# A change to a kernel

A Trainium2 kernel in raw Bass. Each change is traced through the code before it is run; then its result is given, and at the end why.

## The inputs

From the reference program:

~~~python
kernel_name = 'mk_xattn_ffn_d1_seqx_r4_925c16'
~~~

The reference program's inputs, by name, type and shape:

~~~text
x: float32 [32, 128, 1024]
ctx_1024: float32 [32, 128, 256]
L0_xattn_Wq: float32 [128, 128]
L0_xattn_Wk: float32 [128, 128]
L0_xattn_Wv: float32 [128, 128]
L0_xattn_Wskip: float32 [128, 128]
L0_ffn_qweight: int32 [512, 1024]
L0_ffn_scales: float32 [1024, 1]
L0_ffn_zeros: float32 [1024, 1]
L0_ffn_bias: float32 [1024]
~~~

## The kernel

This version passes the check below. Parts that the changes do not touch are left out, as marked.

~~~python
import numpy as np
import concourse.bass as bass
from concourse import mybir
from contextlib import ExitStack
F32 = mybir.dt.float32
F32R = mybir.dt.float32r
F16 = mybir.dt.float16
I32 = mybir.dt.int32
ALU = mybir.AluOpType
ACT = mybir.ActivationFunctionType
AX = mybir.AxisListType
def xattn_ffn_program(nc, x, ctx_in, wq, wk, wv, wskip, qweight, scales, zeros, bias, out):
    B, C, N = x.shape
    M = ctx_in.shape[2]
    OUT = qweight.shape[1]
    P = nc.NUM_PARTITIONS
    HALF = 512
    HALVES = N // HALF
    NT = N // P
    MT = M // P
    CHUNKS = 4
    TPC = NT // CHUNKS
    KT = N // P
    QT = qweight.shape[0] // P
    ZT = OUT // P
    EPS = 1e-5
    XN_SCALE = 1024.0
    P_SCALE = 2.0 ** 14
    V_TOP = 2.0 ** 15
    TINY = 1e-10
    SM_SCALE = 1.0 / float(np.sqrt(np.float32(C)))
    ZP_TERM, BIAS_IN, SEEDS = 8, 10, 11
    ROUND = float(2 ** 23)
    es = ExitStack()
    with es:
        def sb(name, shape, dt=F32):
            return es.enter_context(nc.sbuf_tensor("sb_" + name, shape, dt))
        def pb(name, shape, dt=F32):
            return es.enter_context(nc.psum_tensor("ps_" + name, shape, dt))
        def sem(name):
            return es.enter_context(nc.semaphore("s_" + name))
# ... lines 42 to 44 left out
        KEY, VAL, SKIP = range(3)
        proj = sb("proj", [C, 3, C])
# ... lines 47 to 51 left out
        nib_sb = sb("nib", [P, 2, OUT], I32)
        wf = sb("wf", [P, KT, OUT], F16)
        scale_row = sb("scale_row", [P, OUT])
        zp_sb = sb("zp", [P, 15, ZT])
        zp_small = sb("zp_small", [P, ZT], mybir.dt.uint32)
        seed_src = sb("seed_src", [P, ZT, 4, 32])
        seed_row = sb("seed_row", [P, OUT], F32R)
        seed_l = sb("seed_l", [P, 2, P], F32R)
        rs3 = sb("rs3", [P, 2, 2], F32R)
        x_sb = sb("x", [P, 4, N])
        ctx_sb = sb("ctx", [P, 2, M])
# ... lines 63 to 67 left out
        k_hi, k_lo = (sb(n, [P, 2, M], F32R) for n in ("k_hi", "k_lo"))
# ... lines 69 to 87 left out
        ps_o = [pb(f"o{k}", [P, HALF]) for k in range(HALVES)]
        ps_kv = pb("kv", [P, 2 * M])
        ps_y = [pb(f"y{k}", [P, HALF]) for k in range(HALVES)]
        ps_m = pb("m", [P, HALF])
        x_loaded, ctx_loaded, stored = sems("x_loaded", 4), sems("ctx_loaded", 2), sems("stored", 2)
        wkq_loaded, wvs_loaded = sem("wkq_loaded"), sem("wvs_loaded")
        q_loaded, row_loaded, zs_loaded = sems("q_loaded", QT), sem("row_loaded"), sem("zs_loaded")
        ident_made, ident_zero = sem("ident_made"), sem("ident_zero")
        w_step, w_scaled, proj_done, proj_kept = sem("w_step"), sem("w_scaled"), sem("proj_done"), sem("proj_kept")
        key_done, key_kept, k0_done, xchi0_done, xclo0_done = (sem(n) for n in ("key", "key_kept", "k0", "xchi0", "xclo0"))
        khi_done, klo_done = sem("khi"), sem("klo")
        nib_done, wf_done, zp_step = sem("nib_done"), sem("wf_done"), sem("zp_step")
        src_done, rows_turned, rows_done, seed_made = sem("src"), sem("rows_turned"), sem("rows"), sem("seed_made")
        st1_done, mv1_done, ve1_done, rstd1_done = (sem(n) for n in ("st1", "mv1", "ve1", "rstd1"))
        xc_done, xchi_done, xclo_done = (sem(n) for n in ("xc", "xchi", "xclo"))
        amax_done, kv_done, t_step, kvhi_done, kvlo_done = (sem(n) for n in ("amax", "kv", "t_step", "kvhi", "kvlo"))
        scores_done, max_done, exp_done = sems("scores", CHUNKS), sems("max", CHUNKS), sems("exp", CHUNKS)
# ... lines 105 to 112 left out
        def ran(b, back=0):
            return 0 <= b - back < B
        def nth(k, slots, per=16):
            return (k // slots + 1) * per
        def run_steps(step):
            for t in range(-2, B + 3):
                step(t)
        block = es.enter_context(nc.Block())
        @block.sync
        def _(sp):
# ... lines 123 to 179 left out
                    turn_probs(b, 1)
                if ran(a):
                    turn_xn(a)
            run_steps(step)
            for par in range(2):
                sp.wait_ge(stored[par], 32 * (B // 2))
        @block.gpsimd
        def _(pool):
# ... lines 188 to 192 left out
                               base=0, pattern=[[-1, P]], channel_multiplier=1).then_inc(ident_made, 1)
            pool.wait_ge(ident_made, 2)
            pool.memset(seed_l[:, :, :].bitcast(F32), 0.0).then_inc(seed_made, 1)
            pool.wait_ge(seed_made, 1)
            for k in (2, 3):
                pool.memset(seed_l[32 * k:32 * k + 1, :, :].bitcast(F32), 1.0).then_inc(seed_made, 1)
            pool.wait_ge(seed_made, 3)
            def write_out(c, h):
# ... lines 201 to 206 left out
            def normalise(b, j):
                pool.wait_ge(rsum_done[j], b + 1)
                for t in range(TPC):
                    last = pool.tensor_scalar(prob[:, j, t, :], prob[:, j, t, :], rsum[:, j, t:t + 1], P_SCALE,
                                              ALU.mult, ALU.mult)
                last.then_inc(norm_done[j], 1)
            def inverse_std1(m):
                pool.wait_ge(ve1_done, m + 1)
                if ran(m, 2):
                    pool.wait_ge(kvlo_done, m - 1)
                pool.tensor_tensor(rstd1[:, m % 2:m % 2 + 1], ve1[:, :], neg_half[:, :],
                                   ALU.pow).then_inc(rstd1_done, 1)
            def centred_lo(n, h):
                if h == 0:
                    pool.wait_ge(xchi_done, n)
                cols = slice(h * HALF, (h + 1) * HALF)
                last = pool.tensor_tensor(xc_lo[:, n % 3, cols], xc[:, cols], xc_hi[:, n % 3, cols].bitcast(F32),
                                          ALU.subtract)
                if h == HALVES - 1:
                    last.then_inc(xclo_done, 1)
            def inverse_std2(a):
                pool.wait_ge(ve2_done, a + 1)
                if ran(a, 1):
                    pool.wait_ge(xn_done, a)
                pool.tensor_tensor(rstd2[:, :], ve2[:, :], neg_half[:, :], ALU.pow).then_inc(rstd2_done, 1)
                pool.wait_ge(rstd2_done, a + 1)
                pool.tensor_scalar(nb2[:, :], mv2[:, 0:1], rstd2[:, :], -1.0, ALU.mult,
                                   ALU.mult).then_inc(nb2_done, 1)
            def split_row_sum(a):
                par = a % 2
                pool.wait_ge(xn_done, a + 1)
                if ran(a, 2):
                    pool.wait_ge(rs_loaded[par], nth(a - 2, 2, 48))
                pool.tensor_copy(rs3[:, par, 0:1], rs2[:, :]).then_inc(rshi_done, 1)
                pool.wait_ge(rshi_done, a + 1)
                pool.tensor_tensor(rs3[:, par, 1:2], rs2[:, :], rs3[:, par, 0:1].bitcast(F32),
                                   ALU.subtract).then_inc(rs3_done, 1)
            def xn_low(a):
                pool.wait_ge(xnhi_done, a + 1)
                for k in (0, KT // 2):
                    last = pool.tensor_tensor(xn_lo[:, k:k + KT // 2, :], xn[:, k:k + KT // 2, :],
                                              xn_hi[:, k:k + KT // 2, :], ALU.subtract)
                last.then_inc(xnlo_done, 1)
            def step(t):
                m, n, b, a, c = t + 2, t + 1, t, t - 1, t - 3
                if ran(c):
                    write_out(c, 0)
                    write_out(c, 1)
                if ran(b):
                    normalise(b, 0)
                if ran(m):
                    inverse_std1(m)
                if ran(n) and n > 0:
                    centred_lo(n, 0)
                if ran(b):
                    normalise(b, 1)
                    normalise(b, 2)
                if ran(n) and n > 0:
                    centred_lo(n, 1)
                if ran(a):
                    inverse_std2(a)
                if ran(b):
                    normalise(b, 3)
                if ran(a):
                    split_row_sum(a)
                    xn_low(a)
            run_steps(step)
        @block.scalar
        def _(act):
            for dst, src in ((wk_sb, wk), (wq_sb, wq)):
                act.dma_start(dst[:, :], src).then_inc(wkq_loaded, 16)
            for k, src in ((0, zeros), (1, scales), (BIAS_IN, bias)):
                act.dma_start(zp_sb[:, k, :], src.rearrange("a (p t) -> (a p) t", t=ZT)).then_inc(zs_loaded, 16)
            def keep_projections():
                act.wait_ge(proj_done, 2)
                for k in (VAL, SKIP):
                    act.activation(proj[:, k, :], ps_m[:, (k - VAL) * C:(k - VAL + 1) * C], ACT.Copy,
                                   scale=(1.0, -1.0)[k - VAL]).then_inc(proj_kept, 1)
            def centre(n):
                act.wait_ge(mv1_done, n + 1)
                if ran(n, 1):
                    act.wait_ge(xclo_done, n)
                act.activation(xc[:, :], x_sb[:, n % 4, :], ACT.Identity, bias=mv1[:, 0:1],
                               scale=-1.0).then_inc(xc_done, 1)
            def centred_hi(n):
                act.wait_ge(xc_done, n + 1)
                if ran(n, 3):
                    act.wait_ge(attn_done[1], n - 2)
                act.activation(xc_hi[:, n % 3, :], xc[:, :], ACT.Copy).then_inc(xchi_done, 1)
            def first_centred_hi(h):
                cols = slice(h * HALF, (h + 1) * HALF)
                act.wait_ge(xc_done, 1)
                act.activation(xc_hi[:, 0, cols], xc[:, cols], ACT.Copy).then_inc(xchi0_done, 1)
            def keys_hi(n):
                if n == 0:
                    act.wait_ge(k0_done, 1)
                    act.wait_ge(rstd1_done, 1)
                    act.activation(k_hi[:, 0, :], ps_o[1][:, 0:M], ACT.Copy,
                                   scale=rstd1[:, 0:1]).then_inc(khi_done, 1)
                    return
                act.wait_ge(kv_done, n + 1)
                act.wait_ge(rstd1_done, n + 1)
                if ran(n, 2):
                    act.wait_ge(scores_done[3], n - 1)
                act.activation(k_hi[:, n % 2, :], ps_kv[:, 0:M], ACT.Copy,
                               scale=rstd1[:, n % 2:n % 2 + 1]).then_inc(khi_done, 1)
            def values_hi(n):
                act.wait_ge(t_step, 4 * (n + 1))
                act.wait_ge(kv_done, n + 1)
                if ran(n, 3):
                    act.wait_ge(attn_done[1], n - 2)
                act.activation(wsk_hi[:, n % 3, :], proj[:, SKIP, :], ACT.Copy, scale=sk_scale[:, :])
                act.activation(v_hi[:, n % 3, :], ps_kv[:, M:2 * M], ACT.Copy,
                               scale=v_scale[:, :]).then_inc(kvhi_done, 1)
            def exps(b, j):
                act.wait_ge(max_done[j], b + 1)
                if ran(b, 1):
                    act.wait_ge(plo_done[j // 2], b)
                for t in range(TPC):
                    done = act.activation(prob[:, j, t, :], ps_e[j % 2][:, t, :], ACT.Exp,
                                          bias=neg_max[:, j, t:t + 1], accum_out=esum[:, j, t:t + 1])
                done.then_inc(exp_done[j], 1)
            def probs_hi(b, h):
                act.wait_ge(norm_done[2 * h], b + 1)
                act.wait_ge(norm_done[2 * h + 1], b + 1)
                if ran(b, 1):
                    act.wait_ge(pt_loaded[h], 32 * b)
                act.activation(p_hi[:, h, :, :].rearrange("n k (t m) -> n k t m", m=P),
                               prob[:, 2 * h:2 * h + 2, :, :].rearrange("n j t (k m) -> n k (j t) m", m=P),
                               ACT.Copy).then_inc(phi_done[h], 1)
            def apply_norm2(a):
                act.wait_ge(nb2_done, a + 1)
                if ran(a, 1):
                    act.wait_ge(xnlo_done, a)
                    act.wait_ge(rs3_done, a)
                act.activation(xn[:, :, :].rearrange("c (t e) r -> c t e r", e=2),
                               x1[:, a % 3, :].rearrange("c (t r e) -> c t e r", e=2, r=P),
                               ACT.Identity, bias=nb2[:, :], scale=rstd2[:, :],
                               accum_out=rs2[:, :]).then_inc(xn_done, 1)
            def xn_high(a):
                act.wait_ge(xn_done, a + 1)
                if ran(a, 1):
                    act.wait_ge(xnt_loaded[(a - 1) % 2], nth(a - 1, 2, 32))
                act.activation(xn_hi[:, :, :], xn[:, :, :], ACT.Copy).then_inc(xnhi_done, 1)
            def unpack(k):
                act.wait_ge(nib_done, k + 1)
                act.activation(wf[:, 2 * k, :], nib_sb[:, k % 2, :], ACT.Copy, scale=1.0 / XN_SCALE)
                act.activation(wf[:, 2 * k + 1, :], q_sb[:, k, :], ACT.Copy,
                               scale=1.0 / XN_SCALE).then_inc(wf_done, 1)
            def step(t):
                n, b, a = t + 1, t, t - 1
                if n == 0:
                    centre(0)
                    first_centred_hi(0)
                    keys_hi(0)
                    first_centred_hi(1)
                    keep_projections()
                    values_hi(0)
                elif ran(n):
                    centre(n)
                if ran(b):
                    exps(b, 0)
                if t == 2:
                    unpack(3)
                if ran(n) and n > 0:
                    keys_hi(n)
                    values_hi(n)
                    centred_hi(n)
                if ran(b):
                    exps(b, 1)
                if t in (0, 1):
                    unpack(2 * t)
                if ran(b):
                    exps(b, 2)
                    probs_hi(b, 0)
                    exps(b, 3)
                if ran(a):
                    apply_norm2(a)
                if ran(b):
                    probs_hi(b, 1)
                if ran(a):
                    xn_high(a)
                if t == 0:
                    unpack(1)
            run_steps(step)
        @block.vector
        def _(dve):
            def scale_weights():
                dve.wait_ge(wvs_loaded, 32)
                dve.tensor_reduce(wsum[:, :], wv_sb[:, :], AX.X, ALU.add,
# ... lines 397 to 405 left out
            def stats1(m, h):
                if h == 0:
                    dve.wait_ge(x_loaded[m % 4], nth(m, 4))
                last = dve.bn_stats(st1[:, h, :], x_sb[:, m % 4, h * HALF:(h + 1) * HALF])
                if h == HALVES - 1:
                    last.then_inc(st1_done, 1)
            def aggregate1(m):
                dve.wait_ge(st1_done, m + 1)
                if ran(m, 1):
                    dve.wait_ge(xc_done, m)
                dve.bn_aggr(mv1[:, :], st1[:, :, :]).then_inc(mv1_done, 1)
            def variance1(m):
                dve.wait_ge(mv1_done, m + 1)
                if ran(m, 1):
                    dve.wait_ge(rstd1_done, m)
                dve.tensor_scalar(ve1[:, :], mv1[:, 1:2], EPS, 1.0, ALU.add, ALU.mult).then_inc(ve1_done, 1)
            def context_max(m):
                dve.wait_ge(ctx_loaded[m % 2], nth(m, 2))
                if ran(m, 2):
                    dve.wait_ge(kv_done, m - 1)
                dve.tensor_reduce(amax[:, m % 2:m % 2 + 1], ctx_sb[:, m % 2, :], AX.X, ALU.max,
                                  apply_absolute_value=True).then_inc(amax_done, 1)
# ... lines 428 to 439 left out
            def keep_key():
                dve.wait_ge(key_done, 1)
                dve.tensor_scalar(proj[:, KEY, :], ps_o[0][:, 0:C], -SM_SCALE, None, ALU.mult).then_inc(key_kept, 1)
            def first_centred_lo(h):
                cols = slice(h * HALF, (h + 1) * HALF)
                dve.wait_ge(xchi0_done, h + 1)
                done = dve.tensor_tensor(xc_lo[:, 0, cols], xc[:, cols], xc_hi[:, 0, cols].bitcast(F32), ALU.subtract)
                done.then_inc((xclo0_done, xclo_done)[h], 1)
            def keys_lo(n):
                src = ps_kv if n else ps_o[1]
                dve.wait_ge(khi_done, n + 1)
                dve.scalar_tensor_tensor(k_lo[:, n % 2, :], src[:, 0:M], rstd1[:, n % 2:n % 2 + 1],
                                         k_hi[:, n % 2, :].bitcast(F32), ALU.mult, ALU.subtract).then_inc(klo_done, 1)
            def values_lo(n):
                dve.wait_ge(kvhi_done, n + 1)
                dve.scalar_tensor_tensor(wsk_lo[:, n % 3, :], proj[:, SKIP, :], sk_scale[:, :],
                                         wsk_hi[:, n % 3, :].bitcast(F32), ALU.mult, ALU.subtract)
                dve.scalar_tensor_tensor(v_lo[:, n % 3, :], ps_kv[:, M:2 * M], v_scale[:, :],
                                         v_hi[:, n % 3, :], ALU.mult, ALU.subtract).then_inc(kvlo_done, 1)
            def row_max(b, j):
                dve.wait_ge(scores_done[j], b + 1)
                dve.tensor_reduce(neg_max[:, j, :], ps_e[j % 2][:, :, :], AX.X, ALU.max,
                                  negate=True).then_inc(max_done[j], 1)
            def invert(b, j):
                dve.wait_ge(exp_done[j], b + 1)
                dve.reciprocal(rsum[:, j, :], esum[:, j, :]).then_inc(rsum_done[j], 1)
            def probs_lo(b, h):
                dve.wait_ge(phi_done[h], b + 1)
                dve.tensor_tensor(p_lo[:, h, :, :].rearrange("n k (t m) -> n k t m", m=P),
                                  prob[:, 2 * h:2 * h + 2, :, :].rearrange("n j t (k m) -> n k (j t) m", m=P),
                                  p_hi[:, h, :, :].rearrange("n k (t m) -> n k t m", m=P),
                                  ALU.subtract).then_inc(plo_done[h], 1)
            def residual(a, h):
                cols = slice(h * HALF, (h + 1) * HALF)
                dve.wait_ge(attn_done[h], a + 1)
                if ran(a, 3) and h == 0:
                    dve.wait_ge(out_done[1], a - 2)
                dve.scalar_tensor_tensor(x1[:, a % 3, cols], ps_o[h][:, :], o_scale[:, a % 3:a % 3 + 1],
                                         x_sb[:, a % 4, cols], ALU.mult, ALU.add).then_inc(x1_done[h], 1)
            def stats2(a, h):
                dve.wait_ge(x1_done[h], a + 1)
                last = dve.bn_stats(st2[:, h, :], x1[:, a % 3, h * HALF:(h + 1) * HALF])
                if h == HALVES - 1:
                    last.then_inc(st2_done, 1)
# ... lines 484 to 491 left out
            def scale_product(q, h):
                dve.wait_ge(y_done[h], q + 1)
                if ran(q, 1):
                    dve.wait_ge(out_done[h], q)
                elif h == 0:
                    dve.wait_ge(row_loaded, 16)
                dve.tensor_tensor(prod[:, h, :], ps_y[h][:, :], scale_row[:, h * HALF:(h + 1) * HALF],
                                  ALU.mult).then_inc(prod_done[h], 1)
            def nibbles(k):
                dve.wait_ge(q_loaded[k], 16)
                if k >= 2:
                    dve.wait_ge(wf_done, k - 1)
                dve.tensor_scalar(nib_sb[:, k % 2, :], q_sb[:, k, :], 15, None, ALU.bitwise_and)
                dve.tensor_scalar(q_sb[:, k, :], q_sb[:, k, :], 4, 15, ALU.logical_shift_right,
                                  ALU.bitwise_and).then_inc(nib_done, 1)
            zp_count = [0]
            def link(ins):
                zp_count[0] += 1
                ins.then_inc(zp_step, 1)
                dve.wait_ge(zp_step, zp_count[0])
            def cut(hi, lo, v):
                link(dve.tensor_scalar(hi.bitcast(I32), v.bitcast(I32), -4096, None, ALU.bitwise_and))
                link(dve.tensor_tensor(lo, v, hi, ALU.subtract))
            z, s, recip, quot, qh, ql, sh, sl, rem, tmp = (zp_sb[:, k, :] for k in range(10))
            def zero_point_quotient():
                dve.wait_ge(zs_loaded, 48)
                link(dve.reciprocal(recip, s))
                link(dve.tensor_tensor(quot, z, recip, ALU.mult))
                cut(qh, ql, quot)
                cut(sh, sl, s)
                for n, (u, v) in enumerate(((qh, sh), (qh, sl), (ql, sh), (ql, sl))):
                    link(dve.tensor_tensor(tmp, u, v, ALU.mult))
                    link(dve.tensor_tensor(rem, z if n == 0 else rem, tmp, ALU.subtract))
                link(dve.tensor_tensor(tmp, rem, recip, ALU.mult))
                link(dve.tensor_tensor(quot, quot, tmp, ALU.add))
            def zero_point_factor():
                link(dve.scalar_tensor_tensor(qh, quot, -1.0, quot, ALU.mult, ALU.max))
                link(dve.tensor_scalar(zp_small[:, :], qh, ROUND, None, ALU.is_lt))
                link(dve.tensor_scalar(qh, qh, ROUND, ROUND, ALU.add, ALU.subtract))
                link(dve.tensor_scalar(ql, quot, 0.0, 2.0, ALU.is_ge, ALU.mult))
                link(dve.tensor_scalar(ql, ql, 1.0, None, ALU.subtract))
                link(dve.tensor_tensor(qh, qh, ql, ALU.mult))
                link(dve.copy_predicated(quot, zp_small[:, :], qh))
                link(dve.tensor_scalar(zp_sb[:, ZP_TERM, :], quot, -1.0 / XN_SCALE, None, ALU.mult))
            def seed_sources():
                zs, bs, zh, zl, bh, bl = (zp_sb[:, k, :] for k in (ZP_TERM, BIAS_IN, SEEDS, SEEDS + 1, SEEDS + 2,
                                                                   SEEDS + 3))
                cut(zh, zl, zs)
                link(dve.tensor_tensor(bs, bs, recip, ALU.mult))
                cut(bh, bl, bs)
                for k in range(4):
                    last = dve.tensor_copy(seed_src[:, :, k, :],
                                           zp_sb[:, SEEDS + k, :].unsqueeze(2).broadcast_to((P, ZT, 32)))
                last.then_inc(src_done, 1)
            def seed_rows():
                dve.wait_ge(rows_turned, 2)
                row = seed_row[:, :].rearrange("m (p t) -> m t p", t=ZT)
                for h in range(HALVES):
                    dve.tensor_copy(row[:, 4 * h:4 * h + 4, :],
                                    ps_y[h][:, :].rearrange("m (t p) -> m t p", p=P)).then_inc(rows_done, 1)
            def step(t):
                m, n, b, a, q, c = t + 2, t + 1, t, t - 1, t - 2, t - 3
                if ran(c):
                    scale_product(c, 1)
                if t == -2:
                    stats1(0, 0)
                    stats1(0, 1)
                    aggregate1(0)
                    variance1(0)
                    keep_key()
                    context_max(0)
                    scale_weights()
                    first_centred_lo(0)
                    keys_lo(0)
                    first_centred_lo(1)
                if t == -1:
                    stats1(1, 0)
                    stats1(1, 1)
                    aggregate1(1)
                    variance1(1)
                    context_max(1)
                    value_scale(0)
                    values_lo(0)
                if ran(b):
                    row_max(b, 0)
                if ran(n) and n > 0:
                    value_scale(n)
                if ran(m) and t >= 0:
                    stats1(m, 0)
                    stats1(m, 1)
                    aggregate1(m)
                if ran(b):
                    invert(b, 0)
                if ran(m) and t >= 0:
                    variance1(m)
                if ran(a):
                    residual(a, 0)
# ... lines 589 to 592 left out
                    stats2(a, 0)
                if ran(b):
                    invert(b, 1)
                if ran(n) and n > 0:
                    keys_lo(n)
                    values_lo(n)
                if t in (0, 1):
                    nibbles(2 * t)
                if t == 2:
                    seed_rows()
                if ran(b):
                    invert(b, 2)
                if ran(a):
# ... lines 606 to 611 left out
                if ran(b):
                    invert(b, 3)
                    probs_lo(b, 0)
                if ran(m) and t >= 0:
                    context_max(m)
                if t in (0, 1):
                    nibbles(2 * t + 1)
                if ran(q):
                    scale_product(q, 0)
                if ran(b):
                    probs_lo(b, 1)
                if t == 0:
                    zero_point_quotient()
                if t == 1:
                    zero_point_factor()
                    seed_sources()
            run_steps(step)
        @block.tensor
        def _(pe):
            HI_LO = ((0, 0), (0, 1), (1, 0))
# ... lines 632 to 649 left out
            def scores(b, j):
                if j >= 2:
                    pe.wait_ge(exp_done[j - 2], b + 1)
                elif ran(b, 1):
                    pe.wait_ge(exp_done[j + 2], b)
                for t in range(TPC):
                    cols = slice((j * TPC + t) * P, (j * TPC + t + 1) * P)
                    for i, (s, m) in enumerate(HI_LO):
                        last = pe.matmul(ps_e[j % 2][:, t, :], xc_p[s][:, b % 3, cols], k_p[m][:, b % 2, :],
                                         start=i == 0, stop=i == 2)
                last.then_inc(scores_done[j], 1)
            def keys_values(n):
                pe.wait_ge(ctx_loaded[n % 2], nth(n, 2))
                pe.wait_ge(amax_done, n + 1)
                if ran(n, 1):
                    pe.wait_ge(kvlo_done, n)
                pe.matmul(ps_m[:, HALF - 1:HALF], ones[:, :], amax[:, n % 2:n % 2 + 1], start=True, stop=True)
                if n > 0:
                    pe.matmul(ps_kv[:, 0:M], proj[:, KEY, :], ctx_sb[:, n % 2, :], start=True, stop=True)
                for t in range(MT):
                    last = pe.matmul(ps_kv[:, M + t * P:M + (t + 1) * P], ctx_sb[:, n % 2, t * P:(t + 1) * P],
                                     proj[:, VAL, :], start=True, stop=True)
                last.then_inc(kv_done, 1)
            def skip_attend(a, h):
                cols = slice(h * HALF, (h + 1) * HALF)
                if ran(a, 1):
                    pe.wait_ge(x1_done[h], a)
# ... lines 677 to 684 left out
            def ffn(q, h):
# ... lines 686 to 699 left out
                    pe.wait_ge(rs_loaded[par], nth(q, 2, 48))
                pe.matmul(ps_y[h][:, :], seed_l[:, par, :], seed_row[:, h * HALF:(h + 1) * HALF],
                          start=False, stop=True).then_inc(y_done[h], 1)
            def step(t):
                n, b, a, q = t + 1, t, t - 1, t - 2
                if ran(b):
                    pe.wait_ge(klo_done, b + 1)
                    if b == 0:
                        pe.wait_ge(xclo0_done, 1)
                    else:
                        pe.wait_ge(xclo_done, b + 1)
                    scores(b, 0)
                if t == -1:
                    pe.wait_ge(proj_kept, 2)
                if ran(n):
                    keys_values(n)
                if ran(a):
                    skip_attend(a, 0)
                if ran(b):
                    scores(b, 1)
                    if b == 0:
                        pe.wait_ge(xclo_done, 1)
                    scores(b, 2)
                if t == 2:
                    turn_seed_rows(0)
                    turn_seed_rows(1)
                if ran(a):
                    skip_attend(a, 1)
                if ran(b):
                    scores(b, 3)
                if ran(q):
                    ffn(q, 0)
                    ffn(q, 1)
            run_steps(step)
_INS = ["x", "ctx_1024", "L0_xattn_Wq", "L0_xattn_Wk", "L0_xattn_Wv", "L0_xattn_Wskip",
        "L0_ffn_qweight", "L0_ffn_scales", "L0_ffn_zeros", "L0_ffn_bias"]
def kernel(**inputs):
# ... lines 737 to 740 left out
    for name in _INS:
# ... lines 742 to 745 left out
        args.append(nc.dram_tensor(f"in_{name}_dram", a.shape, mybir.dt.from_np(a.dtype), kind="ExternalInput").ap())
    shape = inputs["x"].shape
    out = nc.dram_tensor("out_dram", shape, mybir.dt.float32, kind="ExternalOutput").ap()
# ... lines 749 to 752 left out
~~~

## The check

Each version is built for the chip and then run in the instruction-level simulator with its race detector on. The run must end, and the outputs must be finite and agree with the reference within bounds. A version can fail by a data race, a semaphore race, a deadlock, NaN or inf, wrong values, a read of memory that it has not written, or a refusal by the build. The simulator fills memory that was never written with NaN and refuses most reads of bytes that still belong to an earlier tile.

## Change 1, to the kernel above

~~~diff
--- before.py
+++ after.py
@@ -29,7 +29,7 @@
     V_TOP = 2.0 ** 15
     TINY = 1e-10
     SM_SCALE = 1.0 / float(np.sqrt(np.float32(C)))
-    ZP_TERM, BIAS_IN, SEEDS = 8, 10, 11
+    ZERO, SCALE, RECIP, QUOT, SPLIT, PRODS, REM, TMP, WORK, TERMS, SEEDS = 0, 1, 2, 3, 4, 8, 12, 13, 14, 16, 18
     ROUND = float(2 ** 23)
     es = ExitStack()
     with es:
@@ -52,8 +52,8 @@
         nib_sb = sb("nib", [P, 2, OUT], I32)
         wf = sb("wf", [P, KT, OUT], F16)
         scale_row = sb("scale_row", [P, OUT])
-        zp_sb = sb("zp", [P, 15, ZT])
-        zp_small = sb("zp_small", [P, ZT], mybir.dt.uint32)
+        zp_sb = sb("zp", [P, 22, ZT])
+        bias_sb = sb("bias", [P, ZT])
         seed_src = sb("seed_src", [P, ZT, 4, 32])
         seed_row = sb("seed_row", [P, OUT], F32R)
         seed_l = sb("seed_l", [P, 2, P], F32R)
@@ -95,6 +95,7 @@
         ident_made, ident_zero = sem("ident_made"), sem("ident_zero")
         w_step, w_scaled, proj_done, proj_kept = sem("w_step"), sem("w_scaled"), sem("proj_done"), sem("proj_kept")
         key_done, key_kept, k0_done, xchi0_done, xclo0_done = (sem(n) for n in ("key", "key_kept", "k0", "xchi0", "xclo0"))
+        k1_done, recip_done = sem("k1"), sem("recip")
         khi_done, klo_done = sem("khi"), sem("klo")
         nib_done, wf_done, zp_step = sem("nib_done"), sem("wf_done"), sem("zp_step")
         src_done, rows_turned, rows_done, seed_made = sem("src"), sem("rows_turned"), sem("rows"), sem("seed_made")
@@ -114,8 +115,8 @@
             return 0 <= b - back < B
         def nth(k, slots, per=16):
             return (k // slots + 1) * per
-        def run_steps(step):
-            for t in range(-2, B + 3):
+        def run_steps(step, first):
+            for t in range(first, B + 3):
                 step(t)
         block = es.enter_context(nc.Block())
         @block.sync
@@ -180,7 +181,7 @@
                     turn_probs(b, 1)
                 if ran(a):
                     turn_xn(a)
-            run_steps(step)
+            run_steps(step, -1)
             for par in range(2):
                 sp.wait_ge(stored[par], 32 * (B // 2))
         @block.gpsimd
@@ -193,7 +194,9 @@
                                base=0, pattern=[[-1, P]], channel_multiplier=1).then_inc(ident_made, 1)
             pool.wait_ge(ident_made, 2)
             pool.memset(seed_l[:, :, :].bitcast(F32), 0.0).then_inc(seed_made, 1)
+            pool.memset(seed_src[:, :, :, :], 0.0).then_inc(zp_step, 1)
             pool.wait_ge(seed_made, 1)
+            pool.wait_ge(zp_step, 1)
             for k in (2, 3):
                 pool.memset(seed_l[32 * k:32 * k + 1, :, :].bitcast(F32), 1.0).then_inc(seed_made, 1)
             pool.wait_ge(seed_made, 3)
@@ -247,6 +250,74 @@
                     last = pool.tensor_tensor(xn_lo[:, k:k + KT // 2, :], xn[:, k:k + KT // 2, :],
                                               xn_hi[:, k:k + KT // 2, :], ALU.subtract)
                 last.then_inc(xnlo_done, 1)
+            zp_count = [1]
+            def link(ins):
+                zp_count[0] += 1
+                ins.then_inc(zp_step, 1)
+                pool.wait_ge(zp_step, zp_count[0])
+            def zp(k, n=1):
+                return zp_sb[:, k:k + n, :]
+            def split(hi, lo, v, tmp):
+                link(pool.tensor_scalar(tmp, v, 4097.0, None, ALU.mult))
+                link(pool.tensor_tensor(hi, tmp, v, ALU.subtract))
+                link(pool.tensor_tensor(hi, tmp, hi, ALU.subtract))
+                link(pool.tensor_tensor(lo, v, hi, ALU.subtract))
+            def zero_point_quotient():
+                pool.wait_ge(zs_loaded, 48)
+                split(zp(SPLIT + 2), zp(SPLIT + 3), zp(SCALE), zp(TMP))
+                pool.wait_ge(recip_done, 1)
+                link(pool.tensor_tensor(zp(QUOT), zp(ZERO), zp(RECIP), ALU.mult))
+                split(zp(SPLIT), zp(SPLIT + 1), zp(QUOT), zp(TMP))
+                link(pool.tensor_tensor(zp(PRODS, 4).rearrange("p (u v) t -> p u v t", v=2),
+                                        zp(SPLIT, 2).unsqueeze(2).broadcast_to((P, 2, 2, ZT)),
+                                        zp(SPLIT + 2, 2).unsqueeze(1).broadcast_to((P, 2, 2, ZT)), ALU.mult))
+                for k in range(4):
+                    link(pool.tensor_tensor(zp(REM), zp(REM if k else ZERO), zp(PRODS + k), ALU.subtract))
+                link(pool.tensor_tensor(zp(TMP), zp(REM), zp(RECIP), ALU.mult))
+                link(pool.tensor_tensor(zp(QUOT), zp(QUOT), zp(TMP), ALU.add))
+            def zero_point_rounding():
+                size, sign, small = zp(WORK), zp(WORK + 1), zp(TMP)
+                link(pool.tensor_scalar(sign, zp(QUOT), 0.0, 2.0, ALU.is_ge, ALU.mult))
+                link(pool.tensor_scalar(sign, sign, 1.0, None, ALU.subtract))
+                link(pool.tensor_tensor(size, zp(QUOT), sign, ALU.mult))
+                link(pool.tensor_scalar(small, size, ROUND, None, ALU.is_lt))
+                link(pool.tensor_scalar(size, size, ROUND, None, ALU.add))
+                link(pool.tensor_scalar(size, size, ROUND, None, ALU.subtract))
+                link(pool.tensor_tensor(size, size, sign, ALU.mult))
+                link(pool.tensor_tensor(size, size, zp(QUOT), ALU.subtract))
+                link(pool.tensor_tensor(size, size, small, ALU.mult))
+                link(pool.tensor_tensor(zp(QUOT), zp(QUOT), size, ALU.add))
+            def seed_sources():
+                link(pool.tensor_scalar(zp(TERMS), zp(QUOT), -1.0 / XN_SCALE, None, ALU.mult))
+                link(pool.tensor_tensor(zp(TERMS + 1), bias_sb[:, :].unsqueeze(1), zp(RECIP), ALU.mult))
+                terms = zp_sb[:, SEEDS:SEEDS + 4, :].rearrange("p (v s) t -> p v s t", s=2)
+                split(terms[:, :, 0, :], terms[:, :, 1, :], zp(TERMS, 2), zp(WORK, 2))
+                pool.tensor_copy(seed_src[:, :, :, 0:2],
+                                 zp(SEEDS, 4).rearrange("p k t -> p t k").unsqueeze(3)
+                                 .broadcast_to((P, ZT, 4, 2))).then_inc(src_done, 1)
+            def run_in():
+                inverse_std1(0)
+                zero_point_quotient()
+                inverse_std1(1)
+                normalise(0, 0)
+                normalise(0, 1)
+                centred_lo(1, 0)
+                normalise(0, 2)
+                centred_lo(1, 1)
+                normalise(0, 3)
+                zero_point_rounding()
+                inverse_std1(2)
+                normalise(1, 0)
+                centred_lo(2, 0)
+                normalise(1, 1)
+                centred_lo(2, 1)
+                inverse_std1(3)
+                normalise(1, 2)
+                normalise(1, 3)
+                seed_sources()
+                inverse_std2(0)
+                split_row_sum(0)
+                xn_low(0)
             def step(t):
                 m, n, b, a, c = t + 2, t + 1, t, t - 1, t - 3
                 if ran(c):
@@ -256,12 +327,12 @@
                     normalise(b, 0)
                 if ran(m):
                     inverse_std1(m)
-                if ran(n) and n > 0:
+                if ran(n):
                     centred_lo(n, 0)
                 if ran(b):
                     normalise(b, 1)
                     normalise(b, 2)
-                if ran(n) and n > 0:
+                if ran(n):
                     centred_lo(n, 1)
                 if ran(a):
                     inverse_std2(a)
@@ -270,13 +341,14 @@
                 if ran(a):
                     split_row_sum(a)
                     xn_low(a)
-            run_steps(step)
+            run_in()
+            run_steps(step, 2)
         @block.scalar
         def _(act):
             for dst, src in ((wk_sb, wk), (wq_sb, wq)):
                 act.dma_start(dst[:, :], src).then_inc(wkq_loaded, 16)
-            for k, src in ((0, zeros), (1, scales), (BIAS_IN, bias)):
-                act.dma_start(zp_sb[:, k, :], src.rearrange("a (p t) -> (a p) t", t=ZT)).then_inc(zs_loaded, 16)
+            for dst, src in ((zp_sb[:, ZERO, :], zeros), (zp_sb[:, SCALE, :], scales), (bias_sb[:, :], bias)):
+                act.dma_start(dst, src.rearrange("a (p t) -> (a p) t", t=ZT)).then_inc(zs_loaded, 16)
             def keep_projections():
                 act.wait_ge(proj_done, 2)
                 for k in (VAL, SKIP):
@@ -304,11 +376,14 @@
                     act.activation(k_hi[:, 0, :], ps_o[1][:, 0:M], ACT.Copy,
                                    scale=rstd1[:, 0:1]).then_inc(khi_done, 1)
                     return
-                act.wait_ge(kv_done, n + 1)
+                if n == 1:
+                    act.wait_ge(k1_done, 1)
+                else:
+                    act.wait_ge(kv_done, n + 1)
                 act.wait_ge(rstd1_done, n + 1)
                 if ran(n, 2):
                     act.wait_ge(scores_done[3], n - 1)
-                act.activation(k_hi[:, n % 2, :], ps_kv[:, 0:M], ACT.Copy,
+                act.activation(k_hi[:, n % 2, :], (ps_y[0] if n == 1 else ps_kv)[:, 0:M], ACT.Copy,
                                scale=rstd1[:, n % 2:n % 2 + 1]).then_inc(khi_done, 1)
             def values_hi(n):
                 act.wait_ge(t_step, 4 * (n + 1))
@@ -353,42 +428,65 @@
                 act.activation(wf[:, 2 * k, :], nib_sb[:, k % 2, :], ACT.Copy, scale=1.0 / XN_SCALE)
                 act.activation(wf[:, 2 * k + 1, :], q_sb[:, k, :], ACT.Copy,
                                scale=1.0 / XN_SCALE).then_inc(wf_done, 1)
+            def run_in():
+                centre(0)
+                first_centred_hi(0)
+                keys_hi(0)
+                first_centred_hi(1)
+                keep_projections()
+                centre(1)
+                exps(0, 0)
+                exps(0, 1)
+                centred_hi(1)
+                exps(0, 2)
+                probs_hi(0, 0)
+                exps(0, 3)
+                keys_hi(1)
+                values_hi(0)
+                probs_hi(0, 1)
+                centre(2)
+                exps(1, 0)
+                centred_hi(2)
+                exps(1, 1)
+                values_hi(1)
+                unpack(0)
+                exps(1, 2)
+                probs_hi(1, 0)
+                exps(1, 3)
+                unpack(1)
+                keys_hi(2)
+                values_hi(2)
+                probs_hi(1, 1)
+                apply_norm2(0)
+                xn_high(0)
             def step(t):
                 n, b, a = t + 1, t, t - 1
-                if n == 0:
-                    centre(0)
-                    first_centred_hi(0)
-                    keys_hi(0)
-                    first_centred_hi(1)
-                    keep_projections()
-                    values_hi(0)
-                elif ran(n):
+                if ran(n):
                     centre(n)
                 if ran(b):
                     exps(b, 0)
-                if t == 2:
-                    unpack(3)
-                if ran(n) and n > 0:
+                if ran(n):
                     keys_hi(n)
                     values_hi(n)
                     centred_hi(n)
                 if ran(b):
                     exps(b, 1)
-                if t in (0, 1):
-                    unpack(2 * t)
+                if t == 2:
+                    unpack(2)
                 if ran(b):
                     exps(b, 2)
                     probs_hi(b, 0)
                     exps(b, 3)
+                if t == 2:
+                    unpack(3)
                 if ran(a):
                     apply_norm2(a)
                 if ran(b):
                     probs_hi(b, 1)
                 if ran(a):
                     xn_high(a)
-                if t == 0:
-                    unpack(1)
-            run_steps(step)
+            run_in()
+            run_steps(step, 2)
         @block.vector
         def _(dve):
             def scale_weights():
@@ -446,7 +544,9 @@
                 done = dve.tensor_tensor(xc_lo[:, 0, cols], xc[:, cols], xc_hi[:, 0, cols].bitcast(F32), ALU.subtract)
                 done.then_inc((xclo0_done, xclo_done)[h], 1)
             def keys_lo(n):
-                src = ps_kv if n else ps_o[1]
+                src = (ps_o[1], ps_y[0], ps_kv)[min(n, 2)]
+                if n == 2:
+                    dve.wait_ge(kvhi_done, 3)
                 dve.wait_ge(khi_done, n + 1)
                 dve.scalar_tensor_tensor(k_lo[:, n % 2, :], src[:, 0:M], rstd1[:, n % 2:n % 2 + 1],
                                          k_hi[:, n % 2, :].bitcast(F32), ALU.mult, ALU.subtract).then_inc(klo_done, 1)
@@ -504,85 +604,93 @@
                 dve.tensor_scalar(nib_sb[:, k % 2, :], q_sb[:, k, :], 15, None, ALU.bitwise_and)
                 dve.tensor_scalar(q_sb[:, k, :], q_sb[:, k, :], 4, 15, ALU.logical_shift_right,
                                   ALU.bitwise_and).then_inc(nib_done, 1)
-            zp_count = [0]
-            def link(ins):
-                zp_count[0] += 1
-                ins.then_inc(zp_step, 1)
-                dve.wait_ge(zp_step, zp_count[0])
-            def cut(hi, lo, v):
-                link(dve.tensor_scalar(hi.bitcast(I32), v.bitcast(I32), -4096, None, ALU.bitwise_and))
-                link(dve.tensor_tensor(lo, v, hi, ALU.subtract))
-            z, s, recip, quot, qh, ql, sh, sl, rem, tmp = (zp_sb[:, k, :] for k in range(10))
-            def zero_point_quotient():
+            def scale_inverse():
                 dve.wait_ge(zs_loaded, 48)
-                link(dve.reciprocal(recip, s))
-                link(dve.tensor_tensor(quot, z, recip, ALU.mult))
-                cut(qh, ql, quot)
-                cut(sh, sl, s)
-                for n, (u, v) in enumerate(((qh, sh), (qh, sl), (ql, sh), (ql, sl))):
-                    link(dve.tensor_tensor(tmp, u, v, ALU.mult))
-                    link(dve.tensor_tensor(rem, z if n == 0 else rem, tmp, ALU.subtract))
-                link(dve.tensor_tensor(tmp, rem, recip, ALU.mult))
-                link(dve.tensor_tensor(quot, quot, tmp, ALU.add))
-            def zero_point_factor():
-                link(dve.scalar_tensor_tensor(qh, quot, -1.0, quot, ALU.mult, ALU.max))
-                link(dve.tensor_scalar(zp_small[:, :], qh, ROUND, None, ALU.is_lt))
-                link(dve.tensor_scalar(qh, qh, ROUND, ROUND, ALU.add, ALU.subtract))
-                link(dve.tensor_scalar(ql, quot, 0.0, 2.0, ALU.is_ge, ALU.mult))
-                link(dve.tensor_scalar(ql, ql, 1.0, None, ALU.subtract))
-                link(dve.tensor_tensor(qh, qh, ql, ALU.mult))
-                link(dve.copy_predicated(quot, zp_small[:, :], qh))
-                link(dve.tensor_scalar(zp_sb[:, ZP_TERM, :], quot, -1.0 / XN_SCALE, None, ALU.mult))
-            def seed_sources():
-                zs, bs, zh, zl, bh, bl = (zp_sb[:, k, :] for k in (ZP_TERM, BIAS_IN, SEEDS, SEEDS + 1, SEEDS + 2,
-                                                                   SEEDS + 3))
-                cut(zh, zl, zs)
-                link(dve.tensor_tensor(bs, bs, recip, ALU.mult))
-                cut(bh, bl, bs)
-                for k in range(4):
-                    last = dve.tensor_copy(seed_src[:, :, k, :],
-                                           zp_sb[:, SEEDS + k, :].unsqueeze(2).broadcast_to((P, ZT, 32)))
-                last.then_inc(src_done, 1)
+                dve.reciprocal(zp_sb[:, RECIP, :], zp_sb[:, SCALE, :]).then_inc(recip_done, 1)
             def seed_rows():
                 dve.wait_ge(rows_turned, 2)
                 row = seed_row[:, :].rearrange("m (p t) -> m t p", t=ZT)
                 for h in range(HALVES):
                     dve.tensor_copy(row[:, 4 * h:4 * h + 4, :],
                                     ps_y[h][:, :].rearrange("m (t p) -> m t p", p=P)).then_inc(rows_done, 1)
+            def run_in():
+                stats1(0, 0)
+                stats1(0, 1)
+                aggregate1(0)
+                variance1(0)
+                keep_key()
+                context_max(0)
+                scale_weights()
+                first_centred_lo(0)
+                keys_lo(0)
+                first_centred_lo(1)
+                stats1(1, 0)
+                stats1(1, 1)
+                aggregate1(1)
+                row_max(0, 0)
+                variance1(1)
+                context_max(1)
+                row_max(0, 1)
+                scale_inverse()
+                invert(0, 0)
+                value_scale(0)
+                invert(0, 1)
+                row_max(0, 2)
+                row_max(0, 3)
+                invert(0, 2)
+                stats1(2, 0)
+                probs_lo(0, 0)
+                invert(0, 3)
+                stats1(2, 1)
+                keys_lo(1)
+                aggregate1(2)
+                values_lo(0)
+                variance1(2)
+                row_max(1, 0)
+                probs_lo(0, 1)
+                row_max(1, 1)
+                invert(1, 0)
+                value_scale(1)
+                nibbles(0)
+                residual(0, 0)
+                invert(1, 1)
+                context_max(2)
+                values_lo(1)
+                row_max(1, 2)
+                row_max(1, 3)
+                stats2(0, 0)
+                nibbles(1)
+                invert(1, 2)
+                stats1(3, 0)
+                stats1(3, 1)
+                aggregate1(3)
+                variance1(3)
+                value_scale(2)
+                residual(0, 1)
+                probs_lo(1, 0)
+                invert(1, 3)
+                stats2(0, 1)
+                aggregate2(0)
+                keys_lo(2)
+                values_lo(2)
+                context_max(3)
+                nibbles(2)
+                probs_lo(1, 1)
             def step(t):
                 m, n, b, a, q, c = t + 2, t + 1, t, t - 1, t - 2, t - 3
                 if ran(c):
                     scale_product(c, 1)
-                if t == -2:
-                    stats1(0, 0)
-                    stats1(0, 1)
-                    aggregate1(0)
-                    variance1(0)
-                    keep_key()
-                    context_max(0)
-                    scale_weights()
-                    first_centred_lo(0)
-                    keys_lo(0)
-                    first_centred_lo(1)
-                if t == -1:
-                    stats1(1, 0)
-                    stats1(1, 1)
-                    aggregate1(1)
-                    variance1(1)
-                    context_max(1)
-                    value_scale(0)
-                    values_lo(0)
                 if ran(b):
                     row_max(b, 0)
-                if ran(n) and n > 0:
+                if ran(n):
                     value_scale(n)
-                if ran(m) and t >= 0:
+                if ran(m):
                     stats1(m, 0)
                     stats1(m, 1)
                     aggregate1(m)
                 if ran(b):
                     invert(b, 0)
-                if ran(m) and t >= 0:
+                if ran(m):
                     variance1(m)
                 if ran(a):
                     residual(a, 0)
@@ -593,12 +701,11 @@
                     stats2(a, 0)
                 if ran(b):
                     invert(b, 1)
-                if ran(n) and n > 0:
+                if ran(n):
                     keys_lo(n)
                     values_lo(n)
-                if t in (0, 1):
-                    nibbles(2 * t)
                 if t == 2:
+                    nibbles(3)
                     seed_rows()
                 if ran(b):
                     invert(b, 2)
@@ -612,20 +719,14 @@
                 if ran(b):
                     invert(b, 3)
                     probs_lo(b, 0)
-                if ran(m) and t >= 0:
+                if ran(m):
                     context_max(m)
-                if t in (0, 1):
-                    nibbles(2 * t + 1)
                 if ran(q):
                     scale_product(q, 0)
                 if ran(b):
                     probs_lo(b, 1)
-                if t == 0:
-                    zero_point_quotient()
-                if t == 1:
-                    zero_point_factor()
-                    seed_sources()
-            run_steps(step)
+            run_in()
+            run_steps(step, 2)
         @block.tensor
         def _(pe):
             HI_LO = ((0, 0), (0, 1), (1, 0))
@@ -664,12 +765,15 @@
                 if ran(n, 1):
                     pe.wait_ge(kvlo_done, n)
                 pe.matmul(ps_m[:, HALF - 1:HALF], ones[:, :], amax[:, n % 2:n % 2 + 1], start=True, stop=True)
-                if n > 0:
+                if n > 1:
                     pe.matmul(ps_kv[:, 0:M], proj[:, KEY, :], ctx_sb[:, n % 2, :], start=True, stop=True)
                 for t in range(MT):
                     last = pe.matmul(ps_kv[:, M + t * P:M + (t + 1) * P], ctx_sb[:, n % 2, t * P:(t + 1) * P],
                                      proj[:, VAL, :], start=True, stop=True)
                 last.then_inc(kv_done, 1)
+            def second_keys():
+                pe.wait_ge(ctx_loaded[1], 16)
+                pe.matmul(ps_y[0][:, 0:M], proj[:, KEY, :], ctx_sb[:, 1, :], start=True, stop=True).then_inc(k1_done, 1)
             def skip_attend(a, h):
                 cols = slice(h * HALF, (h + 1) * HALF)
                 if ran(a, 1):
@@ -700,25 +804,40 @@
                     pe.wait_ge(rs_loaded[par], nth(q, 2, 48))
                 pe.matmul(ps_y[h][:, :], seed_l[:, par, :], seed_row[:, h * HALF:(h + 1) * HALF],
                           start=False, stop=True).then_inc(y_done[h], 1)
+            def keys_ready(b):
+                pe.wait_ge(klo_done, b + 1)
+                pe.wait_ge(xclo_done, b + 1)
+            def run_in():
+                pe.wait_ge(klo_done, 1)
+                pe.wait_ge(xclo0_done, 1)
+                scores(0, 0)
+                scores(0, 1)
+                pe.wait_ge(proj_kept, 2)
+                keys_values(0)
+                second_keys()
+                pe.wait_ge(xclo_done, 1)
+                scores(0, 2)
+                scores(0, 3)
+                keys_ready(1)
+                scores(1, 0)
+                scores(1, 1)
+                keys_values(1)
+                skip_attend(0, 0)
+                scores(1, 2)
+                scores(1, 3)
+                keys_values(2)
+                skip_attend(0, 1)
             def step(t):
                 n, b, a, q = t + 1, t, t - 1, t - 2
                 if ran(b):
-                    pe.wait_ge(klo_done, b + 1)
-                    if b == 0:
-                        pe.wait_ge(xclo0_done, 1)
-                    else:
-                        pe.wait_ge(xclo_done, b + 1)
+                    keys_ready(b)
                     scores(b, 0)
-                if t == -1:
-                    pe.wait_ge(proj_kept, 2)
                 if ran(n):
                     keys_values(n)
                 if ran(a):
                     skip_attend(a, 0)
                 if ran(b):
                     scores(b, 1)
-                    if b == 0:
-                        pe.wait_ge(xclo_done, 1)
                     scores(b, 2)
                 if t == 2:
                     turn_seed_rows(0)
@@ -730,7 +849,8 @@
                 if ran(q):
                     ffn(q, 0)
                     ffn(q, 1)
-            run_steps(step)
+            run_in()
+            run_steps(step, 2)
 _INS = ["x", "ctx_1024", "L0_xattn_Wq", "L0_xattn_Wk", "L0_xattn_Wv", "L0_xattn_Wskip",
         "L0_ffn_qweight", "L0_ffn_scales", "L0_ffn_zeros", "L0_ffn_bias"]
 def kernel(**inputs):
~~~

### Trace

1. Hunks in order.
- The constants gain zp slot names, the last being SEEDS=18.
- `zp_sb` grows from 15 to 22 rows. `bias_sb` replaces `zp_small`.
- Semaphores `k1_done` and `recip_done` are new.
- `run_steps` takes a first trip. SP starts at -1, the other four engines at 2 after a hand-ordered `run_in`.
- Pool zeroes `seed_src`, and takes the zero-point chain from Vector on `zp_step`.
- Scalar loads bias to `bias_sb`. Keys of batch 1 come from `ps_y[0]`. The unpacks move.
- Vector keeps only the reciprocal. `keys_lo(2)` waits on `kvhi_done`.
- PE gains `second_keys` and `keys_ready`.

2. Slots. The highest is SEEDS+3=21, below 22. PRODS covers 8..11, REM 12, TMP 13, WORK 14..15, TERMS 16..17, SPLIT 4..7. No two overlap. ZERO, SCALE and `bias_sb` are written by three DMAs of 16 each, and both `scale_inverse` and the Pool chain wait for the full 48. RECIP is written by Vector with `recip_done`. Pool waits for 1 before QUOT, its first use. All are SBUF operands, so the rule that GpSimd cannot touch PSUM is met.

3. Is `zp_step` unambiguous? The memset makes 1, and `pool.wait_ge(zp_step, 1)` follows. `zp_count=[1]`, so each link waits for 2, 3 and so on. Vector's old increments are gone, leaving one printed producer. The chain waits between every two dependent Pool instructions. The `seed_src` memset is waited before the later `tensor_copy` into columns 0:2.

4. Arithmetic. `split` forms 4097v, then tmp-v, then tmp-(tmp-v), a 12-bit high part. PRODS[u,v] is qh·sh, qh·sl, ql·sh, ql·sl, the old order. Rounding: sign is ±1, size=|q|, adding and subtracting 2^23 rounds, size·sign-q is the correction, masked by `small`, then added. For |q|≥2^23 the mask is 0 and the term finite. The result matches the old predicated copy. TERMS split through "(v s)" gives zh, zl, bh, bl in SEEDS order. The new four-dimensional shapes are [P,2,2,8] and [P,8,4,2], with in and out equal.

5. Do two columns per block suffice? The turned rows become 32k and 32k+1; the others are zero, not NaN. `seed_l` has ones at rows 64 and 96, both covered. Three row-sum DMAs (48) fill the remaining rows; their targets are left out, so rows 0, 1 and 32 are only compatible, not shown.

6. Does `run_in` do each piece of t=-2..1 once?
- Vector: stats1, aggregate1, variance1 and context_max for 0..3; value_scale, keys_lo and values_lo for 0..2; row_max and invert for (0,0..3) and (1,0..3); four probs_lo; residual and stats2 for batch 0; nibbles 0..2.
- Scalar: centre, keys_hi and values_hi for 0..2, eight exps, centred_hi 1 and 2.
- Pool: inverse_std1 0..3, eight normalises, centred_lo 1 and 2.
- PE: keys_values 0..2, eight scores, both skip_attend(0).

The pieces listed each stand once in `run_in`. Nibbles(3), unpack(2) and unpack(3) come at t=2.

7. First crossings for deadlock. Pool blocks on `recip_done`. Vector reaches `scale_inverse` after row_max(0,1), which needs scores(0,1), which needs klo 1 and xclo0 1. Those need rstd1 1, issued by Pool before the block. variance1(1) needs rstd1≥1 only. This closes. value_scale(0) lies before invert(0,1); its printed supplier keys_values(0) needs `proj_kept` 2 and amax 1, both already reachable.

8. Middle crossings.
- scores(0,2) needs exp[0]=1. Scalar runs exps(0,0) after centre(1), which needs mv1 2 and xclo 1: available.
- probs_lo(0,0) needs norm[0] and norm[1], supplied by invert(0,0) and invert(0,1), both earlier.
- keys_lo(1) needs khi 2, so k1 1 and rstd1 2; inverse_std1(1) follows the quotient.
- values_hi(0) follows keys_hi(1) and feeds values_lo(0).
- keys_ready(1) needs xclo 2; centred_lo(1,1) follows normalise(0,2), whose invert precedes probs_lo(0,0).

9. Later crossings.
- residual(0,0) needs attention 0, after keys_values(1) with kvlo 1; probs_lo(0,0) and (0,1) precede, so SP can turn them.
- Pool's inverse_std1(3) needs ve1 4 and kvlo≥2. variance1(3) follows invert(1,2), which needs exps(1,2), after unpack(0) with nib 1. Nothing there needs normalise(1,2).
- probs_hi(1,0) needs norm[0], norm[1] at 2, before inverse_std1(3).
- keys_lo(2) waits kvhi 3. Scalar's values_hi(2) needs t_step 12, and value_scale(2) stands earlier on Vector.
- probs_hi(1,1) needs normalise(1,3), before seed_sources.

No cycle appears. context_max(3) still precedes probs_lo(1,1), as in the old order, so a hidden context load keeps its relation; the SP lines are left out.

10. Trip t=2. nibbles(3) needs wf≥2, given by unpack(1). unpack(2) needs nib 3, already given; unpack(3) follows exps(2,3), whose scores precede ffn(0) on PE. seed_rows needs rows turned after scores(2,2), which need exp[0]=3. `src_done` comes from Pool's `run_in`. All can progress. The last trip uses the unchanged general body.

11. PSUM. `second_keys` writes `ps_y[0]`, 256 fp32 columns, one bank. Scalar reads after k1, Vector after khi 2, so the readers are ordered. turn_seed_rows reuses it after `keys_ready(2)` requires klo≥3, which follows keys_lo(1) on Vector. Any earlier use of `ps_y` in the PE prelude would lie in left-out lines. For batch 2, `kvhi_done` 3 makes Scalar finish reading the `ps_kv` bank before Vector reads it.

12. Could values_hi(n) collide with keys_lo(n) for n≥3? keys_lo waits only khi there, and values_hi may read the same bank. The Trainium skill's PSUM page calls that a collision on the chip. At n≥3 both the order and the waits are untouched, and the check passes the kernel above with that overlap, so the change adds nothing there.

13. Reuse of buffers.
- inverse_std1(3) overwrites rstd1 slot 1 after kvlo 2, past keys_lo(1).
- value_scale(1) and value_scale(2) follow values_lo(0) and values_lo(1), which waited Scalar's reads.
- `ctx_sb` slot 1 is read by second_keys before keys_values(1) on PE; matmuls complete in order, so kv 2 covers it.
- ctx slot 0 and amax reuse wait kv≥1.
- keys_hi(2) waits scores_done[3]≥1.
- exps(1,j) wait plo.

Each closes on a wait, printed but for those of SP and `value_scale`.

14. Weighing. No printed line yields a fault. The riskiest new access is `ps_y[0]` for batch 1's keys, closed by `k1_done`, khi and `pe.wait_ge(klo_done, b + 1)`. Residual doubt lies in SP's hidden trip -2 and the row-sum rows. The forecast is a pass.

Verdict before the run: it passes the check (chance of passing: 77 in 100).

### Result

The version passed the check. It also gave the right result on a Trainium2 chip.

## Why change 1 passed

A near version failed with a data race:

~~~text
PsumBankConflict: PSUM bank conflict (core 0): DVE READ(ps_kv) and the earlier Activation READ(ps_kv) both use PSUM bank 4, partitions 0-31, and nothing orders them: the earlier instruction is Activation instruction #25 and engine DVE is only synchronized with Activation instructions through #23.
Prior Instruction I-2187 : ACT Activation out=[dt.float16@sb_v_hi_set:[[768, 128], [1, 256]]] in=[dt.float32@ps_kv_set+256:[[512, 128], [1, 256]], 0, dt.float32@sb_v_scale_set:[[1, 128], [1, 1]], 0] func=ActivationFunctionType.Copy  update:S[s_kvhi]++1
[cut]
~~~

From that version to this one:

~~~diff
--- before.py
+++ after.py
@@ -384,5 +384,5 @@
                 if ran(n, 2):
                     act.wait_ge(scores_done[3], n - 1)
-                act.activation(k_hi[:, n % 2, :], ps_kv[:, 0:M], ACT.Copy,
+                act.activation(k_hi[:, n % 2, :], (ps_y[0] if n == 1 else ps_kv)[:, 0:M], ACT.Copy,
                                scale=rstd1[:, n % 2:n % 2 + 1]).then_inc(khi_done, 1)
             def values_hi(n):
@@ -545,5 +545,7 @@
                 done.then_inc((xclo0_done, xclo_done)[h], 1)
             def keys_lo(n):
-                src = ps_kv if n else ps_o[1]
+                src = (ps_o[1], ps_y[0], ps_kv)[min(n, 2)]
+                if n == 2:
+                    dve.wait_ge(kvhi_done, 3)
                 dve.wait_ge(khi_done, n + 1)
                 dve.scalar_tensor_tensor(k_lo[:, n % 2, :], src[:, 0:M], rstd1[:, n % 2:n % 2 + 1],
@@ -772,5 +774,5 @@
             def second_keys():
                 pe.wait_ge(ctx_loaded[1], 16)
-                pe.matmul(ps_kv[:, 0:M], proj[:, KEY, :], ctx_sb[:, 1, :], start=True, stop=True).then_inc(k1_done, 1)
+                pe.matmul(ps_y[0][:, 0:M], proj[:, KEY, :], ctx_sb[:, 1, :], start=True, stop=True).then_inc(k1_done, 1)
             def skip_attend(a, h):
                 cols = slice(h * HALF, (h + 1) * HALF)
~~~

The easiest place to break was the run-in's new overlap on the `ps_kv` bank. `ps_kv` is `[P, 2 * M]` fp32, 512 columns: one 2 KiB bank holds keys and values, so a Scalar read of the values and a Vector read of the keys collide although the columns differ. The PSUM skill page states the rule: two engines on one bank and quadrant collide, reads against reads included.

The near version's `second_keys` wrote `ps_kv[:, 0:M]`, and its `keys_lo` read `ps_kv` for every n above 0 with only `khi_done` waited. In Scalar's `run_in`, `keys_hi(1)` stands before `values_hi(0)`, so khi says nothing about the `v_hi` activation behind it. The message names that read, `ps_kv_set+256` with `s_kvhi`, against an unordered Vector read; the Vector instruction is cut off, but the lines place it. `sb_v_hi_set` without an offset is slot 0 of `v_hi`, the slot of `values_hi(0)`. With Scalar's five DMAs counted, #23 is `keys_hi(1)` and #25 is this `v_hi` activation, so the Vector read is that of `keys_lo(1)`, which waited only for khi 2.

This version takes batch 1's keys from `ps_y[0]` on all three engines, so `keys_lo(1)` leaves the bank. For batch 2, where `values_hi(2)` directly follows `keys_hi(2)`, `dve.wait_ge(kvhi_done, 3)` makes Scalar's value read finish first. `values_lo` already waits `kvhi_done`. The near run met the first of these two places, since `values_hi(2)` would write slot 2 of `v_hi`. No chip result for the near version is shown.

The trace in hindsight. Step 11 decided it: it names the bank, the move to `ps_y[0]` and the `kvhi_done` wait. Step 6 lists "residual and stats2 for batch 0" and the rest correctly. Step 12 is false in its premise, though its conclusion holds: for n≥3 there is no overlap. In Vector's `step`, `invert(b, 1)` stands before `keys_lo(n)` and waits `exp_done[1]`, and in Scalar's `step`, `exps(b, 1)` stands after `values_hi(n)`, so Scalar's value read is finished before `keys_lo(n)` starts. The run-in loses this cover: `exps(0, 3)` stands before `keys_hi(1)` and `exps(1, 3)` before `keys_hi(2)`, so no earlier `invert` covers the value reads. Step 5 rested on left-out lines for the row-sum targets, step 7 on those of `value_scale`, step 9 on SP's, step 11 on those that could hold earlier `ps_y` uses; the pass settles them for the simulator, and the right result on a Trainium2 chip was reported separately.

To carry over. When a hand-ordered prologue moves one engine's PSUM read past another's, check each pair of engines reading the same bank, even at disjoint columns, for a semaphore that covers the later read and not just the earlier one.
